# Reordering the Vector-engine body of the expert layer: where the expert pick and the final residual add sit in each trip

A Trainium2 kernel in raw Bass, reviewed for correctness before it was run.

## The reference

~~~python
import numpy as np
import jax
import jax.numpy as jnp
def _softmax(x, axis=-1):
    return jax.nn.softmax(x, axis=axis)
def _gelu(x):
    return jax.nn.gelu(x, approximate=True)
def _silu(x):
    return jax.nn.silu(x)
def _sigmoid(x):
    return jax.nn.sigmoid(x)
def _layernorm(x, axis=-1, eps=1e-05):
    m = jnp.mean(x, axis=axis, keepdims=True)
    v = jnp.var(x, axis=axis, keepdims=True)
    return (x - m) / jnp.sqrt(v + eps)
def _scatter_add(tgt, idx, src, axis=0):
    return tgt.at[idx].add(src)
def _segment_sum(src, seg, n):
    return jax.ops.segment_sum(src, seg, n)
kernel_name = 'mk_vit_tower_d1_tok_img256_r4_30f2f9'
def setup_inputs(seed: int=0):
    np.random.seed(seed)
    _w = jnp.asarray
    def _rec_inputs():
        import jax
        import jax.numpy as jnp
        _rk = jax.random.key(seed)
        x = -0.000125008 + 0.999885 * jax.random.normal(jax.random.fold_in(_rk, 1), (4, 64, 64, 64), jnp.float32)
        return x
    x = _rec_inputs()
    def _L0_tok_setup():
        import jax, jax.numpy as jnp
        import numpy as np
        DIM = 64
        NH = 8
        WH, WW = (8, 8)
        def _rope_axis(x, axis):
            half = x.shape[-1]
            inv_freq = 1.0 / 10000.0 ** (jnp.arange(0, half, 2, dtype=jnp.float32) / half)
            pos = jnp.arange(x.shape[axis], dtype=jnp.float32)
            ang = pos[:, None] * inv_freq
            cos, sin = (jnp.cos(ang), jnp.sin(ang))
            shape = [1, 1, 1, ang.shape[-1]]
            shape[axis] = ang.shape[0]
            cos = cos.reshape(shape).astype(x.dtype)
            sin = sin.reshape(shape).astype(x.dtype)
            x1, x2 = (x[..., 0::2], x[..., 1::2])
            r1 = x1 * cos - x2 * sin
            r2 = x1 * sin + x2 * cos
            return jnp.stack([r1, r2], axis=-1).reshape(x.shape)
        def _rope2(x):
            half = x.shape[-1] // 2
            return jnp.concatenate([_rope_axis(x[..., :half], 1), _rope_axis(x[..., half:], 2)], axis=-1)
        key = jax.random.key(seed)
        ks = jax.random.split(key, 5)
        B, H, W, C = (32, 64, 64, DIM)
        s = 1.0 / np.sqrt(C)
        return {'x': jax.random.normal(ks[0], (B, H, W, C), dtype=jnp.float32), 'qkv_w': jax.random.uniform(ks[1], (3 * C, C), jnp.float32, -s, s), 'qkv_b': jax.random.uniform(ks[2], (3 * C,), jnp.float32, -s, s), 'proj_w': jax.random.uniform(ks[3], (C, C), jnp.float32, -s, s), 'proj_b': jax.random.uniform(ks[4], (C,), jnp.float32, -s, s)}
    _L0_tok_all = _L0_tok_setup()
    _L0_tok_in = {k: v for k, v in _L0_tok_all.items() if k in ('qkv_w', 'qkv_b', 'proj_w', 'proj_b')}
    del _L0_tok_all
    def _L0_attn_setup():
        import jax, jax.numpy as jnp
        import numpy as np
        B, L, DIN, DT_RANK, N = (4, 512, 64, 16, 16)
        def _selective_scan(u, delta, A, Bm, Cm, D):
            deltaA = jnp.einsum('bld,dn->bldn', delta, A)
            deltaBu = jnp.einsum('bld,bld,bln->bldn', delta, u, Bm)
            shifted = jnp.concatenate([deltaA[:, 1:], jnp.zeros_like(deltaA[:, :1])], axis=1)
            cum = jnp.exp(jnp.flip(jnp.cumsum(jnp.flip(shifted, axis=1), axis=1), axis=1))
            x = deltaBu * cum
            x = jnp.cumsum(x, axis=1) / (cum + 1e-12)
            out = jnp.einsum('bldn,bln->bld', x, Cm)
            return out + u * D
        key = jax.random.key(seed)
        k0, k1, k2 = jax.random.split(key, 3)
        inputs = jax.random.normal(k0, (B, L, DIN), dtype=jnp.float32)
        W_dbc = jax.random.normal(k1, (DIN, DT_RANK + 2 * N), dtype=jnp.float32) * 0.05
        W_dt = jax.random.normal(k2, (DT_RANK, DIN), dtype=jnp.float32) * 0.05
        b_dt = jnp.zeros((DIN,), dtype=jnp.float32)
        A_log = jnp.log(jnp.tile(jnp.arange(1, N + 1, dtype=jnp.float32)[None, :], (DIN, 1)))
        D = jnp.ones((DIN,), dtype=jnp.float32)
        return {'inputs': inputs, 'W_dbc': W_dbc, 'W_dt': W_dt, 'b_dt': b_dt, 'A_log': A_log, 'D': D}
    _L0_attn_all = _L0_attn_setup()
    _L0_attn_in = {k: v for k, v in _L0_attn_all.items() if k in ('W_dbc', 'W_dt', 'b_dt', 'A_log', 'D')}
    del _L0_attn_all
    def _L0_ffn_setup():
        import jax, jax.numpy as jnp
        import numpy as np
        B, K, D = (128, 16, 64)
        E = 32
        H = int(D * 0.25)
        key = jax.random.key(seed)
        ks = jax.random.split(key, 7)
        d_rs = D ** (-0.5)
        h_rs = H ** (-0.5)
        x = jax.random.normal(ks[0], (B, K, D), dtype=jnp.float32)
        router_w = jax.random.uniform(ks[1], (E, D), jnp.float32, -d_rs, d_rs)
        router_b = jax.random.uniform(ks[2], (E,), jnp.float32, -d_rs, d_rs)
        W1 = jax.random.uniform(ks[3], (E, D, H), jnp.float32, -h_rs, h_rs)
        b1 = jax.random.uniform(ks[4], (E, H), jnp.float32, -h_rs, h_rs)
        W2 = jax.random.uniform(ks[5], (E, H, D), jnp.float32, -d_rs, d_rs)
        b2 = jax.random.uniform(ks[6], (E, D), jnp.float32, -d_rs, d_rs)
        return {'x': x, 'router_w': router_w, 'router_b': router_b, 'W1': W1, 'b1': b1, 'W2': W2, 'b2': b2}
    _L0_ffn_all = _L0_ffn_setup()
    _L0_ffn_in = {k: v for k, v in _L0_ffn_all.items() if k in ('router_w', 'router_b', 'W1', 'b1', 'W2', 'b2')}
    del _L0_ffn_all
    return {'x': x, 'L0_tok_qkv_w': _L0_tok_in['qkv_w'], 'L0_tok_qkv_b': _L0_tok_in['qkv_b'], 'L0_tok_proj_w': _L0_tok_in['proj_w'], 'L0_tok_proj_b': _L0_tok_in['proj_b'], 'L0_attn_W_dbc': _L0_attn_in['W_dbc'], 'L0_attn_W_dt': _L0_attn_in['W_dt'], 'L0_attn_b_dt': _L0_attn_in['b_dt'], 'L0_attn_A_log': _L0_attn_in['A_log'], 'L0_attn_D': _L0_attn_in['D'], 'L0_ffn_router_w': _L0_ffn_in['router_w'], 'L0_ffn_router_b': _L0_ffn_in['router_b'], 'L0_ffn_W1': _L0_ffn_in['W1'], 'L0_ffn_b1': _L0_ffn_in['b1'], 'L0_ffn_W2': _L0_ffn_in['W2'], 'L0_ffn_b2': _L0_ffn_in['b2']}
def reference(x, L0_tok_qkv_w, L0_tok_qkv_b, L0_tok_proj_w, L0_tok_proj_b, L0_attn_W_dbc, L0_attn_W_dt, L0_attn_b_dt, L0_attn_A_log, L0_attn_D, L0_ffn_router_w, L0_ffn_router_b, L0_ffn_W1, L0_ffn_b1, L0_ffn_W2, L0_ffn_b2):
    import jax
    import jax.numpy as jnp
    def _L0_tok_ref(x, qkv_w, qkv_b, proj_w, proj_b):
        import jax, jax.numpy as jnp
        import numpy as np
        DIM = 64
        NH = 8
        WH, WW = (8, 8)
        def _rope_axis(x, axis):
            half = x.shape[-1]
            inv_freq = 1.0 / 10000.0 ** (jnp.arange(0, half, 2, dtype=jnp.float32) / half)
            pos = jnp.arange(x.shape[axis], dtype=jnp.float32)
            ang = pos[:, None] * inv_freq
            cos, sin = (jnp.cos(ang), jnp.sin(ang))
            shape = [1, 1, 1, ang.shape[-1]]
            shape[axis] = ang.shape[0]
            cos = cos.reshape(shape).astype(x.dtype)
            sin = sin.reshape(shape).astype(x.dtype)
            x1, x2 = (x[..., 0::2], x[..., 1::2])
            r1 = x1 * cos - x2 * sin
            r2 = x1 * sin + x2 * cos
            return jnp.stack([r1, r2], axis=-1).reshape(x.shape)
        def _rope2(x):
            half = x.shape[-1] // 2
            return jnp.concatenate([_rope_axis(x[..., :half], 1), _rope_axis(x[..., half:], 2)], axis=-1)
        B, H, W, C = x.shape
        hd = C // NH
        N = WH * WW
        xw = x.reshape(B, H // WH, WH, W // WW, WW, C).transpose(0, 1, 3, 2, 4, 5).reshape(-1, N, C)
        qkv = xw @ qkv_w.T + qkv_b
        qkv = qkv.reshape(-1, N, 3, NH, hd).transpose(2, 0, 3, 1, 4)
        q, k, v = (qkv[0], qkv[1], qkv[2])
        q = _rope2(q.reshape(-1, WH, WW, hd)).reshape(-1, NH, N, hd)
        k = _rope2(k.reshape(-1, WH, WW, hd)).reshape(-1, NH, N, hd)
        scale = hd ** (-0.5)
        attn = jax.nn.softmax(q * scale @ jnp.swapaxes(k, -2, -1), axis=-1)
        out = (attn @ v).transpose(0, 2, 1, 3).reshape(-1, N, C)
        out = out.reshape(B, H // WH, W // WW, WH, WW, C).transpose(0, 1, 3, 2, 4, 5).reshape(B, H * W, C)
        return out @ proj_w.T + proj_b
    def _L0_attn_ref(inputs, W_dbc, W_dt, b_dt, A_log, D):
        import jax, jax.numpy as jnp
        import numpy as np
        B, L, DIN, DT_RANK, N = (4, 512, 64, 16, 16)
        def _selective_scan(u, delta, A, Bm, Cm, D):
            deltaA = jnp.einsum('bld,dn->bldn', delta, A)
            deltaBu = jnp.einsum('bld,bld,bln->bldn', delta, u, Bm)
            shifted = jnp.concatenate([deltaA[:, 1:], jnp.zeros_like(deltaA[:, :1])], axis=1)
            cum = jnp.exp(jnp.flip(jnp.cumsum(jnp.flip(shifted, axis=1), axis=1), axis=1))
            x = deltaBu * cum
            x = jnp.cumsum(x, axis=1) / (cum + 1e-12)
            out = jnp.einsum('bldn,bln->bld', x, Cm)
            return out + u * D
        A = -jnp.exp(A_log)
        deltaBC = inputs @ W_dbc
        delta, Bm, Cm = jnp.split(deltaBC, [DT_RANK, DT_RANK + N], axis=-1)
        delta = jax.nn.softplus(delta @ W_dt + b_dt)
        return _selective_scan(inputs, delta, A, Bm, Cm, D)
    def _L0_ffn_ref(x, router_w, router_b, W1, b1, W2, b2):
        import jax, jax.numpy as jnp
        import numpy as np
        B, K, D = (128, 16, 64)
        E = 32
        H = int(D * 0.25)
        xf = x.reshape(-1, D)
        logits = xf @ router_w.T + router_b
        idx = jnp.argmax(logits, axis=-1)
        w1t = jnp.take(W1, idx, axis=0)
        h = jnp.einsum('nd,ndh->nh', xf, w1t) + jnp.take(b1, idx, axis=0)
        h = jax.nn.relu(h)
        w2t = jnp.take(W2, idx, axis=0)
        out = jnp.einsum('nh,nhd->nd', h, w2t) + jnp.take(b2, idx, axis=0)
        out = jax.nn.relu(out)
        return out.reshape(x.shape)
    h = _L0_tok_ref(x, L0_tok_qkv_w, L0_tok_qkv_b, L0_tok_proj_w, L0_tok_proj_b)
    h = h + _L0_attn_ref(_layernorm(h, axis=-1), L0_attn_W_dbc, L0_attn_W_dt, L0_attn_b_dt, L0_attn_A_log, L0_attn_D)
    h = h + _L0_ffn_ref(_layernorm(h, axis=-1), L0_ffn_router_w, L0_ffn_router_b, L0_ffn_W1, L0_ffn_b1, L0_ffn_W2, L0_ffn_b2)
    return h
_drawn_inputs = setup_inputs
def setup_inputs(seed=0):
    import zlib
    import numpy as np
    out = dict(_drawn_inputs(seed))
    spreads = {'L0_attn_b_dt': (0.0, 0.8), 'L0_attn_D': (1.0, 0.2)}
    factors = {'L0_attn_W_dbc': 2.701, 'L0_attn_W_dt': 8.0, 'L0_attn_A_log': 5.462, 'L0_ffn_b1': 3.674}
    for name, (base, spread) in spreads.items():
        noise = np.random.default_rng([zlib.crc32(name.encode()), seed]).standard_normal(out[name].shape)
        drawn = base * np.exp(spread * noise) if base else spread * noise
        out[name] = jnp.asarray(drawn.astype(out[name].dtype))
    for name, factor in factors.items():
        out[name] = (out[name] * factor).astype(out[name].dtype)
    return out
~~~

## The kernel before

This version passed the check below.

Parts that the change does not touch are left out, as marked.

~~~python
from contextlib import ExitStack
import concourse.bass as bass
from concourse import mybir
F32 = mybir.dt.float32
I32 = mybir.dt.int32
ALU = mybir.AluOpType
ACT = mybir.ActivationFunctionType
AX = mybir.AxisListType
P = 128
C = 64
NH, HD = 8, 8
SIDE = 64
L = SIDE * SIDE
BATCH = 4
HALVES = 2
SLOTS = BATCH * L // P
QUADS = SLOTS // 4
CHUNKS = 8
WIN = 64
NS = 16
RANK = 16
NE, HID = 32, 16
BIG = 1e30
SCALE = float(HD) ** -0.5
LN_EPS = 1e-5
SCAN_EPS = 1e-12
TAIL = 64
BLK = 448
BLOCKS = (L - TAIL) // BLK
SLOW = 2
EXP_ZERO = -104.0
K_IDENT = 0
K_SWAP = K_IDENT + P
K_COSC = K_SWAP + P
K_SINC = K_COSC + 8
K_HEAD = K_SINC + 8
K_COSR = K_HEAD + NH
K_SINR = K_COSR + 32
K_REV = K_SINR + 32
K_SEG = K_REV + NE
K_EYE = K_SEG + 8 * TAIL
K_WIN = K_EYE + NE
K_END = K_WIN + 2
def vit_layer(nc, x, qkv_w, qkv_b, proj_w, proj_b, w_dbc, w_dt, b_dt, a_log, d_skip,
              router_w, router_b, w1, b1, w2, b2, consts, out):
    ctx = ExitStack()
    with ctx:
        def sb(name, shape, dt=F32):
            return ctx.enter_context(nc.sbuf_tensor(name, shape, dt))
        def sem(name):
            return ctx.enter_context(nc.semaphore(name))
        psum = ctx.enter_context(nc.psum_tensor("psum", [P, 8, 512], F32))
        banks = [psum[:, i, :] for i in range(8)]
        kc = sb("kc", [P, K_END])
        h_all = sb("h_all", [P, SLOTS, C])
        big_a = sb("big_a", [P, HALVES * L])
        big_b = sb("big_b", [P, HALVES * L])
# ... lines 58 to 73 left out
        with ExitStack() as st1:
            def sb1(name, shape, dt=F32):
                return st1.enter_context(nc.sbuf_tensor(name, shape, dt))
# ... lines 77 to 97 left out
            qk_done, q_left, q_right = sem("qk_done"), sem("q_left"), sem("q_right")
            xin = h_all[:, :, :]
            def copy_x(eng, op, n, w, *kind):
                rho, j, c4 = n // 8, n // 2 % 4, n % 2
                eng.wait_ge(x_turned, 2 * n + w + 1)
                at = j * WIN + rho * 8 + c4 * 4
                a = xT[64 * w:64 * w + 64, at:at + 1]
                dst = bass.AP(tensor=a.tensor, offset=a.offset,
                              ap=[list(a.ap[0]), [1, 4], [4 * WIN, 32], [16, 4]])
                bank = banks[4 * w + n % 4]
                return op(dst, bank[0:64, :].rearrange("p (c a b) -> p c a b", c=4, a=32), *kind)
            with nc.Block() as block:
# ... lines 110 to 203 left out
                def _(dve):
# ... lines 205 to 273 left out
                    dve.tensor_scalar(a_neg[:, :], a_neg[:, :], -1.0, None, ALU.mult).then_inc(a_done, 1)
        attention(nc, dict(kc=kc, h_all=h_all, xT=xT, qT=qT, kT=kT, w_v=w_v, w_proj=w_proj,
                           pb_row=pb_row, bv_col=bv_col, banks=banks, u_all=u_all))
        scan_and_experts(nc, dict(kc=kc, psum=psum, h_all=h_all, u=u_all, y=big_b, du=big_a, later=big_c,
                                  spare=(w_v, w_proj), w_delta=w_delta, wd=wd, b_col=b_col, d_col=d_col,
                                  a_neg=a_neg),
                         (router_w, router_b, w1, b1, w2, b2), out)
def attention(nc, t):
    kc, h_all, xT, qT, kT, u_all, banks = (t[n] for n in ("kc", "h_all", "xT", "qT", "kT", "u_all", "banks"))
    w_v, w_proj, pb_row, bv_col = (t[n] for n in ("w_v", "w_proj", "pb_row", "bv_col"))
    ident = kc[:, K_IDENT:K_IDENT + P]
    with ExitStack() as ctx:
        def sb(name, shape, dt=F32):
            return ctx.enter_context(nc.sbuf_tensor(name, shape, dt))
        def sem(name):
            return ctx.enter_context(nc.semaphore(name))
# ... lines 290 to 312 left out
        v_done, v_copied = sem("v_done"), sem("v_copied")
        inv_done, o_done, ot_done, ot_copied = sem("inv_done"), sem("o_done"), sem("ot_done"), sem("ot_copied")
        proj_done, h_done, nsum_done, xc_done = sem("proj_done"), sem("h_done"), sem("nsum_done"), sem("xc_done")
        sq_done, ssum_done, var_done = sem("sq_done"), sem("ssum_done"), sem("var_done")
        rstd_done, xh_done = sem("rstd_done"), sem("xh_done")
        u_turned, u_copied = sem("u_turned"), sem("u_copied")
        LAST = QUADS + 4
# ... lines 320 to 326 left out
        def live(i, lag):
            return not isinstance(i, int) or 0 <= i - lag < QUADS
        def first(i, lag=0):
            return isinstance(i, int) and i - lag <= 0
        with nc.Block() as block:
            @block.sync
            def _(sp):
                def body(i):
                    if not first(i):
                        sp.wait_ge(v_done, i)
                    for d in range(2):
# ... lines 338 to 343 left out
            def _(pool):
# ... lines 345 to 348 left out
                def mask_q(i, k):
                    if not first(i):
                        pool.wait_ge(scores_done, i * 4 + (2 * k - 2))
                    q = slot_pair(qT, i, k).unsqueeze(2).broadcast_to([P, 2, 2, WIN])
                    pool.tensor_tensor(q_st[:, 2 * k:2 * k + 2], q, of_window, ALU.mult).then_inc(q_masked, 1)
                def mask_k(i, s):
                    if not first(i):
                        pool.wait_ge(scores_done, i * 4 + (s - 3))
                    k = slot_pair(kT, i, s // 2)[:, s % 2, :].unsqueeze(1).broadcast_to([P, NH, WIN])
                    pool.tensor_tensor(k_st[:, s], k, mask, ALU.mult).then_inc(k_masked, 1)
                def body(i):
# ... lines 360 to 369 left out
                    if live(i, 4):
                        pool.wait_ge(var_done, i - 3)
                        pool.tensor_tensor(rstd[:, :], var[:, :], mhalf[:, :], ALU.pow).then_inc(rstd_done, 1)
                        pool.wait_ge(rstd_done, i - 3)
                        if not first(i, 4):
                            pool.wait_ge(u_turned, i - 4)
                        pool.tensor_tensor(xh[:, :, :], xc[:, :, :],
# ... lines 377 to 382 left out
            def _(pe):
                pe.wait_ge(ones_set, 2)
                def scores(i, s):
                    pe.wait_ge(k_masked, i * 4 + (s + 1))
                    pe.wait_ge(q_masked, i * 2 + (s // 2 + 1))
                    if not (first(i) and s < 2):
                        pe.wait_ge(low_done, i * 4 + (s - 1))
                    pe.matmul(banks[s % 2][:, :], q_st[:, s], k_st[:, s], start=True, stop=True
                              ).then_inc(scores_done, 1)
                def turn(i, s):
                    pe.wait_ge(prob_done, i * 4 + (s + 1))
                    if not (first(i) and s < 2):
                        pe.wait_ge(prob_t_done, i * 4 + (s - 1))
                    for n in range(4):
# ... lines 397 to 399 left out
                def products(i, s):
                    pe.wait_ge(prob_t_done, i * 4 + (s + 1))
                    pe.wait_ge(v_copied, i * 2 + (s // 2 + 1))
                    if s % 2 == 0 and not first(i):
                        pe.wait_ge(o_done, i * 2 + (s // 2 - 1))
                    o = banks[4 + s // 2][:, (s % 2) * 144:(s % 2) * 144 + 144]
                    for n in range(4):
# ... lines 407 to 410 left out
                def body(i):
# ... lines 412 to 416 left out
                    if live(i, 2):
                        pe.wait_ge(o_done, i * 2 - 2)
                        if not first(i, 2):
                            pe.wait_ge(h_done, i - 2)
                        for n in range(2):
                            m = pe.transpose(banks[7][:, n * P:n * P + P], o_st[:, 2 * n:2 * n + 2, :], ident)
                        m.then_inc(ot_done, 1)
                    if live(i, 0):
                        pe.wait_ge(x_staged, (i + 1) * 64)
                        if not first(i):
                            pe.wait_ge(v_copied, i * 2)
                        for s in range(4):
# ... lines 429 to 464 left out
            def _(act):
                act.wait_ge(ones_set, 2)
                def exps(i, s):
                    act.wait_ge(low_done, i * 4 + (s + 1))
                    if not (first(i) and s < 2):
                        act.wait_ge(turned, i * 4 + (s - 1))
                    act.activation(prob[:, s % 2, :], low[:, s % 2], ACT.Exp).then_inc(prob_done, 1)
                def copy_t(i, s):
                    act.wait_ge(turned, i * 4 + (s + 1))
                    if not (first(i) and s < 2):
                        act.wait_ge(pv_done, i * 4 + (s - 1))
                    act.activation(prob_t[:, s % 2, :], banks[2 + s % 2][:, :], ACT.Copy).then_inc(prob_t_done, 1)
                def copy_v(i, hf):
                    act.wait_ge(v_done, i + 1)
                    if not first(i):
                        act.wait_ge(pv_done, i * 4 + (2 * hf - 2))
                    for e in range(2):
# ... lines 482 to 487 left out
                def body(i):
# ... lines 489 to 492 left out
                    if live(i, 2):
                        act.wait_ge(ot_done, i - 1)
                        if not first(i, 2):
                            act.wait_ge(proj_done, i - 2)
                        for n in range(2):
# ... lines 498 to 521 left out
            def _(dve):
# ... lines 523 to 529 left out
                def lower(i, s):
                    sc = banks[s % 2][:, :].rearrange("p (h k) -> p h k", h=NH)
                    dve.wait_ge(scores_done, i * 4 + (s + 1))
                    dve.tensor_reduce(top[:, s % 2, :], sc, AX.X, ALU.max).then_inc(top_done, 1)
                    dve.wait_ge(top_done, i * 4 + (s + 1))
                    if not (first(i) and s < 2):
                        dve.wait_ge(prob_done, i * 4 + (s - 1))
                    dve.tensor_tensor(low[:, s % 2], sc,
                                      top[:, s % 2, :].unsqueeze(2).broadcast_to([P, NH, WIN]),
                                      ALU.subtract).then_inc(low_done, 1)
                def normalise(i, hf):
                    dve.wait_ge(pv_done, i * 4 + (2 * hf + 2))
                    if not first(i):
                        dve.wait_ge(ot_done, i)
                    o = banks[4 + hf][:, 0:288].rearrange("p (sn w e d) -> p sn w e d", sn=8, w=2, e=2)
# ... lines 545 to 549 left out
                    for w in range(2):
                        q = slice(64 * w, 64 * w + 64)
                        m = dve.tensor_tensor(
# ... lines 553 to 555 left out
                            ALU.mult)
                    m.then_inc(o_done, 1)
                def body(i):
                    if live(i, 0):
                        lower(i, 0)
                    if live(i, 3):
                        h = h_all[:, bass.ds(i * 4 - 12, 4), :]
                        dve.tensor_reduce(nsum[:, :], h, AX.X, ALU.add, negate=True).then_inc(nsum_done, 1)
                        dve.wait_ge(nsum_done, i - 2)
                        if not first(i, 3):
                            dve.wait_ge(xh_done, i - 3)
                        dve.scalar_tensor_tensor(xc[:, :, :], nsum[:, :].unsqueeze(2).broadcast_to([P, 4, C]),
# ... lines 568 to 574 left out
                    if live(i, 3):
                        dve.wait_ge(sq_done, i - 2)
                        dve.tensor_reduce(ssum[:, :], sq[:, :, :], AX.X, ALU.add).then_inc(ssum_done, 1)
                        dve.wait_ge(ssum_done, i - 2)
                        dve.tensor_scalar(var[:, :], ssum[:, :], 1.0 / C, LN_EPS, ALU.mult, ALU.add
# ... lines 580 to 584 left out
                    if live(i, 2):
                        dve.wait_ge(proj_done, i - 1)
                        dve.tensor_tensor(h_all[:, bass.ds(i * 4 - 8, 4), :],
                                          banks[7][:, 256:512].rearrange("p (s d) -> p s d", s=4),
                                          pb_row[:, :].unsqueeze(1).broadcast_to([P, 4, C]), ALU.add
# ... lines 590 to 592 left out
def slot_pair(arr, i, k):
    a = arr[:, bass.ds(i * (2 * WIN) + i // 16 * (L // 2) + k * WIN, L // 2 + WIN)]
    return bass.AP(tensor=a.tensor, offset=a.offset, ap=[list(a.ap[0]), [L // 2, 2], [1, WIN]],
                   dep_tracking_offset=a.dep_tracking_offset)
def raster(arr, at):
    a = arr[:, bass.ds(at, 7 * SIDE + 32)]
    return bass.AP(tensor=a.tensor, offset=a.offset, ap=[list(a.ap[0]), [16, 2], [SIDE, 8], [1, 16]],
                   dep_tracking_offset=a.dep_tracking_offset)
def scan_and_experts(nc, t, moe, out):
    with ExitStack() as ctx:
        def sb(name, shape, dt=F32):
            return ctx.enter_context(nc.sbuf_tensor(name, shape, dt))
# ... lines 605 to 613 left out
def selective_scan(nc, ctx, t, moe):
# ... lines 615 to 618 left out
    def sb(name, shape, dt=F32):
        return ctx.enter_context(nc.sbuf_tensor(name, shape, dt))
    def sem(name):
        return ctx.enter_context(nc.semaphore(name))
# ... lines 623 to 637 left out
    STEP = 1024
    CH = HALVES * L // STEP
# ... lines 640 to 643 left out
    with nc.Block() as block:
# ... lines 645 to 670 left out
        def _(dve):
# ... lines 672 to 678 left out
            for n in range(CH):
                dve.wait_ge(z_done, n + 1)
                z = psum[:, n % 2 * 2:n % 2 * 2 + 2, :].rearrange("p b n -> p (b n)")
                m = slice(n * STEP, n * STEP + STEP)
                dve.tensor_scalar(du[:, m], z, b_col[:, 0:1], 0.0, ALU.add, ALU.max).then_inc(pos_done, 1)
                dve.wait_ge(pos_done, n + 1)
                if n >= 2:
# ... lines 686 to 708 left out
            dve.tensor_copy(alive_n[:, 0:2 * NS], psum[0:1, 7, 0:2 * NS]).then_inc(flag_done, 1)
            dve.tensor_reduce(alive_n[:, 2 * NS:2 * NS + 1], psum[0:1, 7, NS + SLOW:2 * NS], AX.X, ALU.max
                              ).then_inc(flag_done, 1)
        @block.scalar
# ... lines 713 to 763 left out
    CR = 2
# ... lines 765 to 767 left out
    def block_of(arr, blk):
        if isinstance(blk, int):
            return arr[:, :].rearrange("p (a t) -> p a t", a=2)[:, :, blk * BLK:blk * BLK + BLK]
        return arr[:, :].rearrange("p (a t) -> p a t", a=2)[:, :, bass.ds(blk * BLK, BLK)]
    def states(eng, mine, last, start, far, near, end, between):
        credit = CR if last in credited else 0
# ... lines 774 to 781 left out
        def some(lo, hi):
            with eng.Fori(lo, hi) as n:
                is_far = eng.value_load(alive_n[0:1, bass.ds(n, 1)], min_val=0, max_val=P)
                is_near = eng.value_load(alive_n[0:1, bass.ds(n + NS, 1)], min_val=0, max_val=P)
                start(n)
                with eng.If(is_far > 0):
# ... lines 788 to 812 left out
    with nc.Block() as block:
        @block.gpsimd
        def _(pool):
# ... lines 816 to 821 left out
            def start(n):
# ... lines 823 to 825 left out
                pool.wait_ge(y_added, n * BLOCKS + CR)
                pool.tensor_copy(a_n[:, :], a_neg[:, bass.ds(n, 1)]).then_inc(rep_staged, 1)
                pool.wait_ge(rep_staged, n * 5 + 1)
                for w, at in ((w_b, RANK), (w_c, RANK + NS)):
                    for b in range(2):
                        q = slice(64 * b, 64 * b + 64)
                        pool.tensor_copy(w[q, q], wd[q, bass.ds(n + at, 1)].to_broadcast([64, 64])
                                         ).then_inc(rep_staged, 1)
                pool.wait_ge(rep_staged, n * 5 + 5)
# ... lines 835 to 849 left out
        def _(pe):
            def body(q, blk, r):
                for k, w, used, done in ((0, w_b, term_done, b_done), (2, w_c, out_done, c_done)):
                    pe.wait_ge(used, q + (CR - 1))
                    for half in range(HALVES):
                        m = pe.matmul(psum[:, 4 * r + k + half, 0:BLK], w[:, :],
                                      u[:, bass.ds(half * L + blk * BLK, BLK)], start=True, stop=True)
                    m.then_inc(done, 1)
            def start(n):
# ... lines 859 to 886 left out
        def _(dve):
# ... lines 888 to 909 left out
            def end(n):
                dve.tensor_copy(carry[:, :, bass.ds(n, 1)], state[:, :].unsqueeze(2)).then_inc(state_kept, 1)
                dve.wait_ge(state_kept, n * 2 + 2)
            all_n = tail_a[:, :].rearrange("p (n a t) -> p n a t", n=NS, a=2)
# ... lines 914 to 931 left out
                                           tail_a[:, m * 512:m * 512 + 512], 0.0, ALU.mult, ALU.add)
                s.then_inc(tail_sum, 1)
            dve.wait_ge(tail_rec, 1)
            for m in range(2):
                k = slice(m * 1024, m * 1024 + 1024)
                dve.wait_ge(tail_sum, 2 * m + 2)
                dve.tensor_tensor(sums[:, k], sums[:, k], tail_b[:, k], ALU.mult).then_inc(tail_sum, 4)
            for m in range(2):
                k = slice(m * 1024, m * 1024 + 1024)
                dve.wait_ge(tail_sum, 12)
                dve.wait_ge(tail_bc, m + 3)
                dve.tensor_tensor(sums[:, k], sums[:, k], psum[:, 4 + 2 * m:6 + 2 * m, :].rearrange("p b n -> p (b n)"),
                                  ALU.mult).then_inc(tail_out, 1)
            dve.wait_ge(tail_out, 2)
            dve.tensor_reduce(tail_b[:, 0:P], sums.rearrange("p (n x) -> p x n", n=NS), AX.X, ALU.add
                              ).then_inc(tail_out, 1)
            dve.wait_ge(tail_out, 3)
            dve.tensor_tensor(y_tail, y_tail, tail_b[:, 0:P].rearrange("p (a t) -> p a t", a=2), ALU.add
                              ).then_inc(tail_out, 1)
def backwards(arr, at, n):
    ap = arr[:, at + n - 1:at + n]
    return bass.AP(tensor=ap.tensor, offset=ap.offset, ap=[list(ap.ap[0]), [-1, n]])
def store_quad(eng, out, src, i, done):
    at = i // 2 * 512 + i % 2 * 32 + i // 16 * L
    flat = out.rearrange("b t d -> (b t) d")
    for k in range(2):
        for b2 in range(2):
            a = flat[bass.ds(at + (k * 16 + b2 * L), 1), :]
            dst = bass.AP(tensor=a.tensor, offset=a.offset, ap=[[SIDE * C, 8], [C, 16], [1, C]],
                          dep_tracking_offset=a.dep_tracking_offset)
            eng.dma_start(dst, src[:, 2 * k + b2, :]).then_inc(done, 16)
def experts(nc, ctx, t, out):
    kc, psum, y, h_all, w1x, w2x, b2x, rwx, rb_row = (
        t[n] for n in ("kc", "psum", "y", "h_all", "w1x", "w2x", "b2x", "rwx", "rb_row"))
    ident = kc[:, K_IDENT:K_IDENT + P]
    def sb(name, shape, dt=F32):
        return ctx.enter_context(nc.sbuf_tensor(name, shape, dt))
    def sem(name):
        return ctx.enter_context(nc.semaphore(name))
    y_st = sb("y_st", [P, 2, P])
    h_seen = sb("h_seen", [P, 1])
    nsum = sb("m_nsum", [P, 4])
    xc = sb("m_xc", [P, 4, C])
    sq = sb("m_sq", [P, 4, C])
    ssum = sb("m_ssum", [P, 4])
    var = sb("m_var", [P, 4])
    mhalf = sb("m_mhalf", [P, 4])
    rstd = sb("m_rstd", [P, 4])
    xh = sb("m_xh", [P, 4, C])
    lg = sb("lg", [P, 4, NE])
    best = sb("best", [P, 4])
    rank = sb("rank", [P, 4, NE])
    best_rank = sb("best_rank", [P, 4])
    mark = sb("mark", [P, 4, 2, NE])
    comb_t = sb("comb_t", [P, 2, 4 * P])
    hid = sb("hid", [P, 2, 4 * P])
    best_o = sb("best_o", [P, 4, C])
    out_st = sb("out_st", [P, 4, C])
    power_set = sem("m_power_set")
    y_staged, y_turned, h_done = sem("y_staged"), sem("y_turned"), sem("m_h_done")
    nsum_done, xc_done, sq_done, ssum_done = sem("m_nsum_done"), sem("m_xc_done"), sem("m_sq_done"), sem("m_ssum_done")
    var_done, rstd_done, xh_done = sem("m_var_done"), sem("m_rstd_done"), sem("m_xh_done")
    x_turned, x_copied, logits_done, lg_done = sem("m_x_turned"), sem("m_x_copied"), sem("logits_done"), sem("lg_done")
    best_done, eq_done, rank_done, chosen = sem("best_done"), sem("eq_done"), sem("rank_done"), sem("chosen")
    mark_done, mark_turned, mark_copied = sem("mark_done"), sem("mark_turned"), sem("mark_copied")
    hid_done, relu_done, collapsed = sem("hid_done"), sem("relu_done"), sem("collapsed")
    o_done, picked, out_made, stored = sem("m_o_done"), sem("picked"), sem("out_made"), sem("stored")
    LAST = QUADS + 2
    HID_BANK = (4, 5, 7, 2)
    def steps(eng, body):
        for i in range(4):
            body(i, i % 2)
        with eng.Fori(2, QUADS // 2) as pair:
            for par in range(2):
                body(pair * 2 + par, par)
        for i in range(QUADS, LAST + 1):
            body(i, i % 2)
    def live(i, lag):
        return not isinstance(i, int) or 0 <= i - lag < QUADS
    def first(i, lag=0):
        return isinstance(i, int) and i - lag <= 0
    def by_slot(rows, par):
        return comb_t[rows, par, :].rearrange("p (k b q) -> p b k q", k=2, b=2)
    with nc.Block() as block:
        @block.sync
        def _(sp):
            for i in range(1):
                sp.wait_ge(out_made, i + 1)
                store_quad(sp, out, out_st[:, :, :], i, stored)
            with sp.Fori(1, QUADS) as i:
                sp.wait_ge(out_made, i + 1)
                store_quad(sp, out, out_st[:, :, :], i, stored)
            sp.wait_ge(stored, QUADS * 64)
        @block.gpsimd
        def _(pool):
            pool.memset(mhalf[:, :], -0.5).then_inc(power_set, 1)
            pool.wait_ge(power_set, 1)
            def body(i, par):
                if not live(i, 0):
                    return
                pool.wait_ge(xc_done, i + 1)
                pool.tensor_tensor(sq[:, :, :], xc[:, :, :], xc[:, :, :], ALU.mult).then_inc(sq_done, 1)
                pool.wait_ge(var_done, i + 1)
                pool.tensor_tensor(rstd[:, :], var[:, :], mhalf[:, :], ALU.pow).then_inc(rstd_done, 1)
                pool.wait_ge(rstd_done, i + 1)
                if not first(i):
                    pool.wait_ge(x_turned, i)
                pool.tensor_tensor(xh[:, :, :], xc[:, :, :], rstd[:, :].unsqueeze(2).broadcast_to([P, 4, C]),
                                   ALU.mult).then_inc(xh_done, 1)
            steps(pool, body)
        @block.tensor
        def _(pe):
            def hidden(i, par, g):
                if not first(i):
                    pe.wait_ge(collapsed, i * 2 + (g // 2 - 1))
                pe.matmul(psum[:, HID_BANK[g], :], w1x[:, g * 8:g * 8 + 8, :], comb_t[:, par, :],
                          start=True, stop=True).then_inc(hid_done, 1)
            def body(i, par):
                if live(i, 1):
                    pe.wait_ge(xh_done, i)
                    if not first(i, 1):
                        pe.wait_ge(lg_done, i - 1)
                    for n in range(2):
                        m = pe.transpose(psum[:, 1, n * P:n * P + P], xh[:, 2 * n:2 * n + 2, :], ident)
                    m.then_inc(x_turned, 1)
                if live(i, 0):
                    pe.wait_ge(y_staged, i + 1)
                    if not first(i):
                        pe.wait_ge(h_done, i)
                    for n in range(2):
                        m = pe.transpose(psum[:, 0, n * P:n * P + P], y_st[:, n, :], ident)
                    m.then_inc(y_turned, 1)
                if live(i, 2):
                    pe.wait_ge(mark_copied, i - 1)
                    hidden(i - 2, par, 0)
                if live(i, 1):
                    pe.wait_ge(x_copied, i)
                    for s in range(4):
                        m = pe.matmul(psum[:, 1, 256 + s * NE:256 + s * NE + NE],
                                      comb_t[0:C, 1 - par, s * P:s * P + P], rwx[:, :],
                                      start=True, stop=True, skip_group_check=True)
                    m.then_inc(logits_done, 1)
                if live(i, 2):
                    for g in range(1, 4):
                        hidden(i - 2, par, g)
                    if not first(i, 2):
                        pe.wait_ge(picked, i - 2)
                    for s in range(4):
                        m = pe.matmul(psum[:, 6, s * P:s * P + P], comb_t[:, par, s * P:s * P + P], b2x[:, :, :],
                                      start=(s == 0), stop=False, skip_group_check=True)
                if live(i, 1):
                    pe.wait_ge(chosen, i)
                    if not first(i, 1):
                        pe.wait_ge(mark_copied, i - 1)
                    for n in range(2):
                        m = pe.transpose(psum[:, 3, n * P:n * P + P], mark[:, 2 * n:2 * n + 2, :, :], ident)
                    m.then_inc(mark_turned, 1)
                if live(i, 2):
                    pe.wait_ge(collapsed, i * 2 - 2)
                    for s in range(4):
                        for g in range(2):
                            m = pe.matmul(psum[:, 6, s * P:s * P + P], hid[:, g, s * P:s * P + P],
                                          w2x[:, 2 * g:2 * g + 2, :], start=False, stop=(g == 1),
                                          skip_group_check=True)
                    m.then_inc(o_done, 1)
            steps(pe, body)
        @block.scalar
        def _(act):
            def body(i, par):
                if live(i, 0):
                    if not first(i):
                        act.wait_ge(y_turned, i)
                    act.activation(y_st[:, :, :].rearrange("p k (r x) -> p k r x", r=8),
                                   raster(y, i // 2 * 512 + i % 2 * 32), ACT.Copy).then_inc(y_staged, 1)
                if live(i, 1):
                    act.wait_ge(x_turned, i)
                    if not first(i, 2):
                        act.wait_ge(o_done, i - 2)
                    for b in range(2):
                        a = act.activation(by_slot(slice(0, C), 1 - par)[:, b],
                                           psum[64 * b:64 * b + 64, 1, 0:256].rearrange("p (k q) -> p k q", k=2),
                                           ACT.Copy)
                    a.then_inc(x_copied, 1)
                if live(i, 2):
                    for g in range(2):
                        act.wait_ge(hid_done, i * 4 + (2 * g - 7))
                        if not first(i, 2):
                            act.wait_ge(o_done, i - 2)
                        act.activation(hid[:, g, :], psum[:, HID_BANK[2 * g], :], ACT.Relu).then_inc(relu_done, 1)
                if live(i, 1):
                    act.wait_ge(mark_turned, i)
                    for b in range(2):
                        a = act.activation(by_slot(slice(C, P), 1 - par)[:, b],
                                           psum[64 * b:64 * b + 64, 3, 0:256].rearrange("p (k q) -> p k q", k=2),
                                           ACT.Copy)
                    a.then_inc(mark_copied, 1)
            steps(act, body)
        @block.vector
        def _(dve):
            def body(i, par):
                if live(i, 3):
                    dve.wait_ge(o_done, i - 2)
                    dve.tensor_reduce(best_o[:, :, :], psum[:, 6, :].rearrange("p (s g d) -> p s d g", s=4, g=2), AX.X,
                                      ALU.max).then_inc(picked, 1)
                    dve.wait_ge(picked, i - 2)
                    if not first(i, 3):
                        dve.wait_ge(stored, i * 64 - 192)
                    dve.scalar_tensor_tensor(out_st[:, :, :], best_o[:, :, :], 0.0,
                                             h_all[:, bass.ds(i * 4 - 12, 4), :], ALU.max, ALU.add
                                             ).then_inc(out_made, 1)
                if live(i, 0):
                    h = h_all[:, bass.ds(i * 4, 4), :]
                    dve.wait_ge(y_turned, i + 1)
                    dve.tensor_tensor(h, h, psum[:, 0, 0:256].rearrange("p (s d) -> p s d", s=4), ALU.add
                                      ).then_inc(h_done, 1)
                    dve.wait_ge(h_done, i + 1)
                    dve.memset(h_seen[:, :], 0.0)
                    dve.tensor_reduce(nsum[:, :], h, AX.X, ALU.add, negate=True).then_inc(nsum_done, 1)
                    dve.wait_ge(nsum_done, i + 1)
                    if not first(i):
                        dve.wait_ge(xh_done, i)
                    dve.scalar_tensor_tensor(xc[:, :, :], nsum[:, :].unsqueeze(2).broadcast_to([P, 4, C]),
                                             1.0 / C, h, ALU.mult, ALU.add).then_inc(xc_done, 1)
                if live(i, 1):
                    dve.wait_ge(logits_done, i)
                    dve.tensor_tensor(lg[:, :, :], psum[:, 1, 256:256 + 4 * NE].rearrange("p (s e) -> p s e", s=4),
                                      rb_row[:, :].unsqueeze(1).broadcast_to([P, 4, NE]), ALU.add
                                      ).then_inc(lg_done, 1)
                    dve.wait_ge(lg_done, i)
                    dve.tensor_reduce(best[:, :], lg[:, :, :], AX.X, ALU.max).then_inc(best_done, 1)
                    dve.wait_ge(best_done, i * 2 - 1)
                    dve.tensor_tensor(rank[:, :, :], lg[:, :, :], best[:, :].unsqueeze(2).broadcast_to([P, 4, NE]),
                                      ALU.is_equal).then_inc(eq_done, 1)
                if live(i, 0):
                    dve.wait_ge(sq_done, i + 1)
                    dve.tensor_reduce(ssum[:, :], sq[:, :, :], AX.X, ALU.add).then_inc(ssum_done, 1)
                if live(i, 1):
                    dve.wait_ge(eq_done, i)
                    dve.tensor_tensor(rank[:, :, :], rank[:, :, :],
                                      kc[:, K_REV:K_REV + NE].unsqueeze(1).broadcast_to([P, 4, NE]), ALU.mult
                                      ).then_inc(rank_done, 1)
                if live(i, 0):
                    dve.wait_ge(ssum_done, i + 1)
                    dve.tensor_scalar(var[:, :], ssum[:, :], 1.0 / C, LN_EPS, ALU.mult, ALU.add
                                      ).then_inc(var_done, 1)
                if live(i, 1):
                    dve.wait_ge(rank_done, i)
                    dve.tensor_reduce(best_rank[:, :], rank[:, :, :], AX.X, ALU.max).then_inc(best_done, 1)
                    dve.wait_ge(best_done, i * 2)
                    if not first(i, 1):
                        dve.wait_ge(mark_turned, i - 1)
                    dve.tensor_tensor(mark[:, :, 1, :], rank[:, :, :],
                                      best_rank[:, :].unsqueeze(2).broadcast_to([P, 4, NE]), ALU.is_equal
                                      ).then_inc(mark_done, 1)
                    dve.wait_ge(mark_done, i)
                    dve.tensor_scalar(mark[:, :, 0, :], mark[:, :, 1, :], -1.0, None, ALU.add).then_inc(chosen, 1)
                if live(i, 2):
                    for g in range(2):
                        dve.wait_ge(hid_done, i * 4 + (2 * g - 6))
                        dve.wait_ge(relu_done, i * 2 + (g - 3))
                        dve.tensor_tensor(hid[:, g, :], hid[:, g, :], psum[:, HID_BANK[2 * g + 1], :], ALU.max
                                          ).then_inc(collapsed, 1)
            steps(dve, body)
_INS = ['x', 'L0_tok_qkv_w', 'L0_tok_qkv_b', 'L0_tok_proj_w', 'L0_tok_proj_b', 'L0_attn_W_dbc',
        'L0_attn_W_dt', 'L0_attn_b_dt', 'L0_attn_A_log', 'L0_attn_D', 'L0_ffn_router_w',
        'L0_ffn_router_b', 'L0_ffn_W1', 'L0_ffn_b1', 'L0_ffn_W2', 'L0_ffn_b2']
def constants():
    import numpy as np
    k = np.zeros((P, K_END), np.float32)
    k[:, K_IDENT:K_IDENT + P] = np.eye(P)
    p = np.arange(P)
    d = p % 4
    k[p ^ 1, K_SWAP + p] = 1.0
    freq = (1.0 / 10000.0 ** (np.arange(0, 4, 2, dtype=np.float32) / 4)).astype(np.float32)
    ang = np.arange(8, dtype=np.float32)[:, None] * freq
    cos, sin = np.cos(ang).astype(np.float32), np.sin(ang).astype(np.float32)
    cos4 = np.repeat(cos, 2, axis=1)
    sin4 = np.stack([-sin, sin], axis=-1).reshape(8, 4)
    k[:, K_COSC:K_COSC + 8] = cos4[:, d].T
    k[:, K_SINC:K_SINC + 8] = sin4[:, d].T
    k[:, K_COSR:K_COSR + 32] = cos4.reshape(-1)
    k[:, K_SINR:K_SINR + 32] = sin4.reshape(-1)
    k[p, K_HEAD + p % 32 // 4] = 1.0
    k[:, K_REV:K_REV + NE] = NE - np.arange(NE)
    seg = np.ones((8, TAIL), np.float32)
    seg[:, 0] = 0.0
    k[:, K_SEG:K_SEG + 8 * TAIL] = seg.reshape(-1)
    k[p, K_EYE + p % NE] = 1.0
    for w in range(2):
        k[:, K_WIN + w] = p // 32 % 2 == w
    return k
def kernel(**inputs):
    import numpy as np
    import concourse.bacc as bacc
    from concourse.bass_utils import run_bass_kernel_spmd
    nc = bacc.Bacc("TRN2", target_bir_lowering=False, num_devices=1)
    arrays, args = {}, []
    for name in _INS:
        a = np.ascontiguousarray(inputs[name])
        arrays[f"in_{name}"] = a
        args.append(nc.dram_tensor(f"in_{name}", a.shape, mybir.dt.from_np(a.dtype), kind="ExternalInput").ap())
    arrays["constants"] = constants()
    args.append(nc.dram_tensor("constants", (P, K_END), F32, kind="ExternalInput").ap())
    args.append(nc.dram_tensor("out_0", (BATCH, L, C), F32, kind="ExternalOutput").ap())
    vit_layer(nc, *args)
    r = run_bass_kernel_spmd(nc, [arrays], core_ids=[0])
    return r.results[0]["out_0"]
~~~

## The change

The Vector engine's trip in `experts` now starts with the residual add into `h`, so `h_done` goes out as soon as `y_turned` arrives. The max over the two expert halves of PSUM bank 6 follows and fills the time until `h_done` can be waited on. It still releases bank 6 to the Tensor engine early through `picked`. The last step, relu plus residual into `out_st`, moves to the end of the trip, so the waits on `picked` and on the output store no longer hold up the layernorm and router work.

~~~diff
--- before.py
+++ after.py
@@ -1128,23 +1128,18 @@
             steps(act, body)
         @block.vector
         def _(dve):
             def body(i, par):
-                if live(i, 3):
-                    dve.wait_ge(o_done, i - 2)
-                    dve.tensor_reduce(best_o[:, :, :], psum[:, 6, :].rearrange("p (s g d) -> p s d g", s=4, g=2), AX.X,
-                                      ALU.max).then_inc(picked, 1)
-                    dve.wait_ge(picked, i - 2)
-                    if not first(i, 3):
-                        dve.wait_ge(stored, i * 64 - 192)
-                    dve.scalar_tensor_tensor(out_st[:, :, :], best_o[:, :, :], 0.0,
-                                             h_all[:, bass.ds(i * 4 - 12, 4), :], ALU.max, ALU.add
-                                             ).then_inc(out_made, 1)
                 if live(i, 0):
                     h = h_all[:, bass.ds(i * 4, 4), :]
                     dve.wait_ge(y_turned, i + 1)
                     dve.tensor_tensor(h, h, psum[:, 0, 0:256].rearrange("p (s d) -> p s d", s=4), ALU.add
                                       ).then_inc(h_done, 1)
+                if live(i, 3):
+                    dve.wait_ge(o_done, i - 2)
+                    dve.tensor_reduce(best_o[:, :, :], psum[:, 6, :].rearrange("p (s g d) -> p s d g", s=4, g=2), AX.X,
+                                      ALU.max).then_inc(picked, 1)
+                if live(i, 0):
                     dve.wait_ge(h_done, i + 1)
                     dve.memset(h_seen[:, :], 0.0)
                     dve.tensor_reduce(nsum[:, :], h, AX.X, ALU.add, negate=True).then_inc(nsum_done, 1)
                     dve.wait_ge(nsum_done, i + 1)
@@ -1190,8 +1185,15 @@
                         dve.wait_ge(hid_done, i * 4 + (2 * g - 6))
                         dve.wait_ge(relu_done, i * 2 + (g - 3))
                         dve.tensor_tensor(hid[:, g, :], hid[:, g, :], psum[:, HID_BANK[2 * g + 1], :], ALU.max
                                           ).then_inc(collapsed, 1)
+                if live(i, 3):
+                    dve.wait_ge(picked, i - 2)
+                    if not first(i, 3):
+                        dve.wait_ge(stored, i * 64 - 192)
+                    dve.scalar_tensor_tensor(out_st[:, :, :], best_o[:, :, :], 0.0,
+                                             h_all[:, bass.ds(i * 4 - 12, 4), :], ALU.max, ALU.add
+                                             ).then_inc(out_made, 1)
             steps(dve, body)
 _INS = ['x', 'L0_tok_qkv_w', 'L0_tok_qkv_b', 'L0_tok_proj_w', 'L0_tok_proj_b', 'L0_attn_W_dbc',
         'L0_attn_W_dt', 'L0_attn_b_dt', 'L0_attn_A_log', 'L0_attn_D', 'L0_ffn_router_w',
         'L0_ffn_router_b', 'L0_ffn_W1', 'L0_ffn_b1', 'L0_ffn_W2', 'L0_ffn_b2']
~~~

## The check

The check is the build for the chip, then a run in the instruction-level simulator with its race detector on. The run must end, and the outputs must be finite and agree with the reference within bounds. The ways it can end:

A. it passes
B. a data race: two accesses to the same memory (SBUF, PSUM or DRAM) that nothing orders, a PSUM bank conflict among them
C. a semaphore race: a wait that different increments can meet, or an increment or clear that is not ordered with a wait and can change what the wait sees
D. deadlock or hang: instructions wait on each other for ever, whether the build finds the cycle, the simulator stops, or the run times out
E. NaN or inf turns up in an output or on the way
F. wrong values: finite, but they differ from the reference by more than the check allows
G. a read of memory that was never written or still holds another tile's data, or an access out of bounds
H. the build refuses the kernel: no space, an operand or instruction that the hardware rules do not allow, or a check of the builder such as low-precision accumulation
I. the chip stops the program with an error

## The review, before the run

QUADS is 128/4 = 32. `steps` runs trips 0–3 unrolled, 4–31 in the loop and 32–34 unrolled. The pick and store part is live in trips 3–34.

**Deadlock.**
- Trip i of Vector first waits `y_turned` for i+1, which PE raises early in its own trip i. Before that, PE needs `xh_done` i, `lg_done` i-1, `h_done` i and `y_staged` i+1. All of these come from Vector's trip i-1 or from engines that do not need Vector's trip i.
- The reduce then waits `o_done` i-2, the end of PE trip i-1. That needs `chosen` i-1 and `collapsed` 2(i-1)-2, both produced in Vector's trip i-1.
- PE's `pe.wait_ge(picked, i - 2)` comes after its `y_turned` increment, so putting the h add ahead of the reduce closes no cycle.
- `stored` at (i-3)*64 needs quads 0..i-4, whose `out_made` came by the end of trip i-1. Safe.

**Counts.** `picked` is i-2 after trip i and ends at 32. `o_done` also ends at 32, and `out_made` at 32 for SP's 1 + 31 waits. In trips 33 and 34 only the split live(i,3) pieces and the hid collapse (trip 33) remain. The counts match and no semaphore gains a second producer.

**PSUM.** Bank 0 is read by the h add after `y_turned` and rewritten after `h_done`. Bank 6 is read after `o_done` and rewritten after `picked`. Unchanged and safe.

**h_all.** The final add reads quad i-3 while the current add writes quad i. The read-back of `h` still follows `dve.wait_ge(h_done, i + 1)`. Safe.

**out_st.** Rewritten only after the `stored` wait. Safe.

**best_o, read after write.** `dve.wait_ge(picked, i - 2)` still precedes the reader. Safe.

**best_o, write after read.** This place deserves the least trust. There is one buffer, `best_o = sb("best_o", [P, 4, C])`. The reader in trip i-1 is the `scalar_tensor_tensor` and the next writer is the reduce in trip i.

In the old order the reader came before the hid collapse of its own trip. PE waits `collapsed` i*2-2 before raising `o_done`, and the next reduce waits for that `o_done`. So the chain reader → collapse → `collapsed` → PE → `o_done` → next reduce ordered the pair.

Now the reader is the last instruction of the trip, after both `collapsed` increments. Take the reader in trip 3 and the reduce in trip 4:
- The reduce waits `o_done` >= 2, the end of PE trip 3. That needs `collapsed` >= 4, which Vector raised before the reader.
- The h add between them waits `y_turned` >= 5, whose inputs also all precede the reader.
- The reader's only increment is `out_made`, which leads to SP and `stored`. The reduce waits for neither.

At trips 33 and 34 the reader and the overwriting reduce are adjacent Vector instructions, with only a wait on an earlier `o_done` between them. Only program order on one engine separates the two accesses.

On the chip this order is probably harmless. The Trainium skill, "VectorE: DVE Perf Modes", describes a drain between instructions but says it does not make a same-engine read-after-write safe; it does not settle the opposite direction.

The question is whether the race detector accepts program order for a same-engine overwrite. The surrounding code behaves as if it does not:
- `top[:, s % 2, :]` is doubled, though Vector both writes and reads it.
- `end(n)` waits for its own `state_kept` right after copying `state` out.
- Other visible single-buffered Vector temporaries (`nsum`, `best`, `rank`, `best_rank`, `ssum`) have a semaphore path from last reader to next writer.

`best_o` is now the exception. A wait on `out_made` before the reduce, or two copies of `best_o`, would close it.

**Numerics, shapes and uninitialised reads.** Operands and formulas are unchanged; every read follows its write.

Chances: A 41%, B 50%, C 2%, D 2%, E 1%, F 2%, G 1%, H 1%, I 0%.

Forecast: B.

## The result

The version failed with a data race.

~~~text
RaceCondition: Single-core race (core 0)
WRITE(best_o) without proper synchronization with prior op READ(best_o) which is DVE instruction #915, but this WRITE is only synchronized with DVE instructions through #914.
Prior Instruction I-3978 : DVE TensorScalarPtr wait:S[picked]>=1 out=[dt.float32@out_st_set:[[256, 128], [1, 256]]] in=[dt.float32@best_o_set:[[256, 128], [1, 256]], 0, dt.float32@h_all_set:[[8192, 128], [1, 256]]] op0=AluOpType.max reverse0=False op1=AluOpType.add reverse1=False apply_transpose=False is_tensor_scalar_addr=False is_scalar_tensor_tensor=True is_tensor_tensor_scan=False negate_second_output=False  update:S[out_made]++1
Current Instruction I-4001 : DVE TensorReduce wait:S[m_o_done]>=R[DVE_tmp_3998] out=[dt.float32@best_o_set:[[256, 128], [1, 256]]] in=[dt.float32@psum_set+3072:[[4096, 128], [128, 4], [1, 64], [64, 2]]] op=AluOpType.max axis=AxisListType.X  update:S[picked]++1
~~~

## The repair

A later version passed the same check. Against the failing version:

~~~diff
--- before.py
+++ after.py
@@ -1129,18 +1129,20 @@
         @block.vector
         def _(dve):
             def body(i, par):
                 if live(i, 0):
                     h = h_all[:, bass.ds(i * 4, 4), :]
                     dve.wait_ge(y_turned, i + 1)
                     dve.tensor_tensor(h, h, psum[:, 0, 0:256].rearrange("p (s d) -> p s d", s=4), ALU.add
                                       ).then_inc(h_done, 1)
                 if live(i, 3):
+                    if not first(i, 3):
+                        dve.wait_ge(out_made, i - 3)
                     dve.wait_ge(o_done, i - 2)
                     dve.tensor_reduce(best_o[:, :, :], psum[:, 6, :].rearrange("p (s g d) -> p s d g", s=4, g=2), AX.X,
                                       ALU.max).then_inc(picked, 1)
                 if live(i, 0):
                     dve.wait_ge(h_done, i + 1)
                     dve.memset(h_seen[:, :], 0.0)
                     dve.tensor_reduce(nsum[:, :], h, AX.X, ALU.add, negate=True).then_inc(nsum_done, 1)
                     dve.wait_ge(nsum_done, i + 1)
                     if not first(i):
~~~

## Why

**The fault.** `best_o` has one copy. The reduce that ends in `ALU.max).then_inc(picked, 1)` writes it, and the `scalar_tensor_tensor` that makes `out_st` reads it. The change moved the reader to the end of the Vector engine's trip, behind both increments of `collapsed`. No semaphore then led from the reader in trip i-1 to the writer in trip i.

**Which trips.** The prior instruction in the message waits `S[picked]>=1`. Since the wait is for i - 2, this is trip 3, which is unrolled. The current instruction waits for `m_o_done` against a register, so it lies in the loop. The first write of `best_o` after trip 3 is in trip 4, the first loop trip.

**The arithmetic.** In trip 4 the reduce waits `o_done` >= 2.
- The Tensor engine gives its second `o_done` at the end of its trip 3, after `pe.wait_ge(collapsed, i * 2 - 2)`, that is 4.
- The Vector engine raises `collapsed` to 2 in trip 2 and to 4 in trip 3, the last step being the g = 1 collapse.
- In trip 3 that collapse stands directly before the reader, with only the wait on `picked` between them.

So the wait covers Vector instructions up to the g = 1 collapse and stops one short of the reader. This fits "READ(best_o) which is DVE instruction #915" and "only synchronized with DVE instructions through #914". The reader's only signal is `out_made`, which only the sync engine waited on. The `h` add in between waits `y_turned` >= 5, whose Vector-side inputs also all come before the reader.

In the version before, the reader stood at the head of its trip, ahead of the collapse. The chain collapse, `collapsed`, `o_done`, reduce therefore covered it, although the reader itself raised neither semaphore in it.

**The repair.** `dve.wait_ge(out_made, i - 3)` before the reduce removes the race. The reader adds 1 to `out_made` in each of trips 3 to i-1, which gives exactly i - 3. In trip 4 the wait is for 1, the increment of the reader in the message. No other instruction raises `out_made`, so the wait holds only once that reader has completed. This is a cure: it adds the missing completion order.

It closes no cycle, since the awaited reader is earlier on the same engine and needs only `picked` and `stored` from earlier work. The guard `if not first(i, 3):` only leaves the wait out in trip 3, where no earlier reader exists. The repair has no other lines, and the new instruction order stays.

**Not settled.** The failing run stopped at this report, so it does not show whether the values would have been right. Two copies of `best_o` might also have served (not run).

## On a chip

Nothing shown settles it. The Trainium skill, page "VectorE: DVE Perf Modes", describes a pipeline drain between Vector instructions but adds that a next instruction which is not held starts earlier. Between two instructions it measures stale data only for a read that follows a write, and nothing for a write that follows a read. Harm looks unlikely, since the reader comes first in the same queue and the `h` add stands between the two in trips 4 to 31, but no chip run shows it.

## The review in hindsight

The review named the cause and chose the right letter. The deciding step was to trace the old ordering chain of `best_o`, "reader → collapse → `collapsed` → PE → `o_done` → next reduce", and see that the move took the reader out of it. Its example of trips 3 and 4 is the pair in the tool's message, and its proposed wait on `out_made` is the repair.

It left open whether the detector accepts program order on one engine, and judged this from the habits of the surrounding code. That same-engine waits are often required in raw Bass pointed the same way; the message confirms that program order did not count.

One omission: "At trips 33 and 34 the reader and the overwriting reduce are adjacent" leaves out trip 32. `live(32, 0)` is already false there, so the reader of trip 31 and the reduce of trip 32 are adjacent too. This does not alter the finding.

## What to carry to other kernels

When an instruction is moved within a pipelined loop body, look for waits that covered it only because it stood ahead of some other increment on its engine. For each single-copy buffer it touches, trace a semaphore path from the last reader in one trip to the first writer in the next, with numbers. Program order on one engine did not satisfy this race detector, even for a write after a read. If the moved instruction already raises a semaphore, check whether a wait on that count before the overwrite supplies the missing path, that no other instruction raises it, and that the wait closes no cycle.
